# A change to a kernel

A Trainium2 kernel in Tile for eight cores. Each change is traced through the code before it is run; then its result is given, and at the end why.

## The inputs

From the reference program:

~~~python
kernel_name = 'mk_recurrent_d2_jaxref_r4_5bc175'
~~~

The reference program's inputs, by name, type and shape, before any split over the cores:

~~~text
L0_attn_x: bfloat16 [4, 1024, 256]
L0_attn_Wz: bfloat16 [256, 256]
L0_attn_bz: bfloat16 [256]
L0_attn_Wh: bfloat16 [256, 256]
L0_attn_bh: bfloat16 [256]
L0_ffn_gate_weight: bfloat16 [16, 256]
L0_ffn_e_bias: bfloat16 [16]
L0_ffn_gate_proj: bfloat16 [16, 128, 256]
L0_ffn_up_proj: bfloat16 [16, 128, 256]
L0_ffn_down_proj: bfloat16 [16, 256, 128]
L1_attn_theta: bfloat16 [16, 16]
L1_attn_W_c: bfloat16 [256, 256]
L1_attn_b_c: bfloat16 [256]
L1_ffn_router_w: bfloat16 [16, 256]
L1_ffn_correction_bias: bfloat16 [16]
L1_ffn_gate_w: bfloat16 [16, 256, 64]
L1_ffn_up_w: bfloat16 [16, 256, 64]
L1_ffn_down_w: bfloat16 [16, 64, 256]
L1_ffn_shared_gate_w: bfloat16 [512, 256]
L1_ffn_shared_up_w: bfloat16 [512, 256]
L1_ffn_shared_down_w: bfloat16 [256, 512]
~~~

## The kernel

This version passes the check below.

~~~python
from contextlib import ExitStack
import numpy as np
import concourse.bass as bass
from concourse import mybir
from concourse.libnrt import (
    PhysicalAddress,
    get_dma_mask_from_physical,
    logical_to_physical_core_id,
)
from concourse.masks import make_identity
BF = mybir.dt.bfloat16
F32 = mybir.dt.float32
I32 = mybir.dt.int32
ACT = mybir.ActivationFunctionType
OP = mybir.AluOpType
AX = mybir.AxisListType
ENG = mybir.EngineType
MESH = ("core_a", "core_b")
GROUPS = [list(range(8))]
BIG = 3.0e38
TWO_PI = 6.283185307179586
TINY = 1.0e-30
def input_shard_spec():
    return {"L0_attn_x": (MESH, "hbm", None)}
def route(arm, rank):
    node = arm.node_id_4
    lg = arm.logical - arm.logical % 8 + rank
    src = logical_to_physical_core_id(arm.logical % 128, node & 1, trn_type="TRN2")
    dst = logical_to_physical_core_id(lg % 128, node & 1, trn_type="TRN2")
    pa = PhysicalAddress.from_phys(dst, node_id=node)
    return pa, get_dma_mask_from_physical(src, dst)
def kernel(tc, ins, outs):
    nc = tc.nc
    out = outs[0]
    x_d = ins["L0_attn_x"]
    pid = nc.partition_id()
    V, A, G, P, S = nc.vector, nc.scalar, nc.gpsimd, nc.tensor, nc.sync
    masks = np.zeros((8, 9), np.float32)
    for r in range(8):
        masks[r, r - 1 if r % 2 else 8] = 1.0
    mask_d = nc.inline_tensor(masks, name="carry_mask")
    cT_d = nc.dram_tensor("combT_scratch", [3, 16, 256], BF, kind="Internal")
    def flat(name, pat):
        return ins[name][:].rearrange(pat)
    with (
        tc.tile_pool(name="w", bufs=1) as wp,
        tc.tile_pool(name="act", bufs=1) as ap,
        tc.tile_pool(name="rot", bufs=3) as rp,
        tc.tile_pool(name="small", bufs=2) as sp,
        tc.tile_pool(name="ps", bufs=2, space=bass.MemoryType.PSUM) as pp,
        ExitStack() as order,
    ):
        order.enter_context(tc.manual_schedule())
        xt = ap.tile([128, 4, 256], BF, name="xt")
        for hf in range(2):
            A.dma_start(
                out=xt[:, 2 * hf : 2 * hf + 2, :],
                in_=x_d[0, 256 * hf : 256 * hf + 256, :].rearrange("(t p) c -> p t c", p=128),
            )
        ident = wp.tile([128, 128], BF, name="ident")
        make_identity(nc, ident[:])
        nhalf = wp.tile([128, 2], F32, name="nhalf")
        G.memset(nhalf[:], -0.5)
        junk = wp.tile([128, 512], BF, name="junk")
        V.memset(junk[:], 0.0)
        tiny = wp.tile([128, 1], F32, name="tiny")
        V.memset(tiny[:], TINY)
        warm = wp.tile([128, 1], F32, name="warm")
        A.activation(warm[:], tiny[:], ACT.Sigmoid)
        hall = ap.tile([9, 256], F32, name="hall")
        V.memset(hall[:], 2.0)
        gs = wp.tile([128, 4, 8], F32, name="gs")
        V.memset(gs[:], -BIG)
        top2 = wp.tile([128, 4, 4, 8], F32, name="top2")
        V.memset(top2[:], 2.0e38)
        top4 = wp.tile([128, 4, 2, 8], F32, name="top4")
        V.memset(top4[:], 2.0e38)
        def vec2(name):
            t = wp.tile([128, 2], BF, name=name + "_b")
            with nc.allow_non_contiguous_dma(reason="bias columns"):
                G.dma_start(out=t[:], in_=ins[name][:].rearrange("(k p) -> p k", p=128))
            return t
        def row(name, n):
            t = wp.tile([128, n], BF, name=name + "_r")
            G.dma_start(out=t[:], in_=ins[name][:].unsqueeze(0).to_broadcast([128, n]))
            return t
        gwT = wp.tile([128, 2, 16], BF, name="gwT")
        wzT = wp.tile([128, 2, 256], BF, name="wzT")
        whT = wp.tile([128, 2, 256], BF, name="whT")
        gpT = wp.tile([128, 2, 2048], BF, name="gpT")
        upT = wp.tile([128, 2, 2048], BF, name="upT")
        dnT = wp.tile([128, 1, 4096], BF, name="dnT")
        gp_f = flat("L0_ffn_gate_proj", "e i h -> (e i) h")
        up_f = flat("L0_ffn_up_proj", "e i h -> (e i) h")
        dn_f = flat("L0_ffn_down_proj", "e h i -> (e h) i")
        T_ = S.dma_start_transpose
        T_(out=gwT[:], in_=ins["L0_ffn_gate_weight"][:])
        T_(out=wzT[:], in_=ins["L0_attn_Wz"][:])
        T_(out=whT[:], in_=ins["L0_attn_Wh"][:])
        def l0_weights(lo, hi, what):
            s, s2 = slice(lo, hi), slice(2 * lo, 2 * hi)
            if "g" in what:
                T_(out=gpT[:, :, s], in_=gp_f[s, :])
                T_(out=upT[:, :, s], in_=up_f[s, :])
            if "d" in what:
                T_(out=dnT[:, :, s2], in_=dn_f[s2, :])
        l0_weights(0, 512, "g")
        l0_weights(512, 1024, "g")
        l0_weights(1024, 2048, "g")
        l0_weights(0, 1024, "d")
        l0_weights(1024, 2048, "d")
        rwT = wp.tile([128, 2, 16], BF, name="rwT")
        sgT = wp.tile([128, 2, 512], BF, name="sgT")
        suT = wp.tile([128, 2, 512], BF, name="suT")
        sdT = wp.tile([128, 4, 256], BF, name="sdT")
        wcT = wp.tile([128, 2, 256], BF, name="wcT")
        gw1 = wp.tile([128, 2, 16, 64], BF, name="gw1")
        uw1 = wp.tile([128, 2, 16, 64], BF, name="uw1")
        dw1 = wp.tile([128, 8, 256], BF, name="dw1")
        T_(out=rwT[:], in_=ins["L1_ffn_router_w"][:])
        T_(out=sgT[:], in_=ins["L1_ffn_shared_gate_w"][:])
        T_(out=suT[:], in_=ins["L1_ffn_shared_up_w"][:])
        T_(out=sdT[:], in_=ins["L1_ffn_shared_down_w"][:])
        T_(out=wcT[:], in_=ins["L1_attn_W_c"][:])
        eb_r = row("L0_ffn_e_bias", 16)
        bz_b = vec2("L0_attn_bz")
        bh_b = vec2("L0_attn_bh")
        mw = wp.tile([9, 1], F32, name="mw")
        with nc.allow_non_contiguous_dma(reason="mask column"):
            G.dma_start(out=mw[:], in_=mask_d[bass.ds(pid, 1), :].rearrange("o n -> n o"))
        cb_r = row("L1_ffn_correction_bias", 16)
        bc_r = row("L1_attn_b_c", 256)
        sel16 = wp.tile([16, 16, 128], BF, name="sel16")
        V.tensor_copy(sel16[:], ident[0:16, 0:16].unsqueeze(2).to_broadcast([16, 16, 128]))
        sel64 = wp.tile([16, 16, 64], BF, name="sel64")
        def ln_stats(src, tag, mid=None):
            st = sp.tile([128, 2, 6], F32, name="st" + tag, tag="st")
            mv = sp.tile([128, 2, 2], F32, name="mv" + tag, tag="mv")
            for t in range(2):
                V.bn_stats(out=st[:, t, :], in_=src[:, t, :])
            if mid:
                mid()
            for t in range(2):
                V.bn_aggr(out=mv[:, t, :], in_=st[:, t, :])
            rs = sp.tile([128, 2], F32, name="rs" + tag, tag="rs")
            ve = sp.tile([128, 2], F32, name="ve" + tag, tag="ve")
            V.tensor_scalar(out=ve[:], in0=mv[:, :, 1], scalar1=1e-5, scalar2=None, op0=OP.add)
            G.tensor_tensor(out=rs[:], in0=ve[:], in1=nhalf[:], op=OP.pow)
            return mv, rs
        def ln_apply(src, mv, rs, tag, dve_tiles):
            nm = sp.tile([128, 2], F32, name="nmr" + tag, tag="nmr")
            V.scalar_tensor_tensor(out=nm[:], in0=mv[:, :, 0], scalar=-1.0, in1=rs[:], op0=OP.mult, op1=OP.mult)
            xn = sp.tile([128, 2, 256], BF, name="xn" + tag, tag="xn")
            for t in range(2):
                if t in dve_tiles:
                    V.tensor_scalar(
                        out=xn[:, t, :], in0=src[:, t, :], scalar1=mv[:, t, 0:1], scalar2=rs[:, t : t + 1],
                        op0=OP.subtract, op1=OP.mult,
                    )
                else:
                    A.activation(xn[:, t, :], src[:, t, :], ACT.Identity, bias=nm[:, t : t + 1], scale=rs[:, t : t + 1])
            return xn
        def ln_transpose(xn, dst, hf, tag, eng):
            pt = pp.tile([128, 2, 2, 128], BF, name="pt" + tag, tag="m")
            for t in range(2):
                for k in range(2):
                    P.transpose(out=pt[:, k, t, :], in_=xn[:, t, 128 * k : 128 * k + 128], identity=ident[:])
            (V.tensor_copy if eng == "v" else A.copy)(
                dst[:, :, 256 * hf : 256 * hf + 256], pt[:].rearrange("p k t c -> p k (t c)")
            )
        def router_logits(xnT, wT, t0, nt, layer):
            tg = "L%d%d" % (layer, t0)
            lg = pp.tile([128, nt, 16], F32, name="lg" + tg, tag="m")
            for t in range(nt):
                for k in range(2):
                    c0 = 128 * (t0 + t)
                    P.matmul(lg[:, t, :], lhsT=xnT[:, k, c0 : c0 + 128], rhs=wT[:, k, :], start=k == 0, stop=k == 1)
            sl = sp.tile([128, nt, 16], F32, name="sl" + tg, tag="sl")
            if layer == 0:
                A.activation(sl[:], lg[:], ACT.Sigmoid)
            else:
                A.activation(sl[:], lg[:], ACT.Silu, bias=tiny[:])
            return lg, sl
        def router_pick(lg, sl, bias, t0, nt, layer):
            tg = "L%d%d" % (layer, t0)
            def T(shape, nm):
                return sp.tile(shape, F32, name=nm + tg, tag=nm)
            if layer == 0:
                sc = sl
            else:
                sc = T([128, nt, 16], "sc")
                V.tensor_scalar(out=sc[:], in0=lg[:], scalar1=TINY, scalar2=None, op0=OP.add)
                V.reciprocal(out=sc[:], in_=sc[:])
                V.tensor_tensor(out=sc[:], in0=sc[:], in1=sl[:], op=OP.mult)
            sb = T([128, nt, 16], "sb")
            V.tensor_tensor(out=sb[:], in0=sc[:], in1=bias, op=OP.add)
            v = sb[:].rearrange("p t (g a b) -> p (t g) a b", g=4, a=2, b=2)
            hi = T([128, 4 * nt, 2], "hi")
            lo = T([128, 4 * nt, 2], "lo")
            V.tensor_tensor(out=hi[:], in0=v[:, :, :, 0], in1=v[:, :, :, 1], op=OP.max)
            V.tensor_tensor(out=lo[:], in0=v[:, :, :, 0], in1=v[:, :, :, 1], op=OP.min)
            c3 = T([128, 4 * nt, 3], "c3")
            V.tensor_tensor(out=c3[:, :, 0], in0=hi[:, :, 0], in1=hi[:, :, 1], op=OP.add)
            V.tensor_tensor(out=c3[:, :, 1:3], in0=hi[:], in1=lo[:], op=OP.add)
            V.tensor_reduce(
                out=gs[:, 0:nt, 0:4], in_=c3[:].rearrange("p (t g) c -> p t g c", t=nt), axis=AX.X, op=OP.max
            )
            rep = T([128, nt, 8], "rep")
            tmp = T([128, nt, 16], "tmp")
            for t in range(nt):
                V.max(out=top2[:, t, 0, :], in_=gs[:, t, :])
            for t in range(nt):
                V.match_replace(
                    out=rep[:, t, :], in_to_replace=top2[:, t, :, 0:2], in_values=gs[:, t, :], imm_value=BIG
                )
            tv = tmp[:].rearrange("p t (g a) -> p t g a", g=4)
            sv = sb[:].rearrange("p t (g a) -> p t g a", g=4)
            if layer == 0:
                gm = T([128, nt, 4], "gm")
                V.tensor_scalar(out=gm[:], in0=rep[:, :, 0:4], scalar1=1.0e38, scalar2=None, op0=OP.is_ge)
                V.tensor_tensor(out=tv, in0=sv, in1=gm[:].unsqueeze(3).to_broadcast([128, nt, 4, 4]), op=OP.mult)
            else:
                off = T([128, nt, 4], "off")
                V.tensor_scalar(
                    out=off[:], in0=rep[:, :, 0:4], scalar1=1.0e38, scalar2=-1.0e37, op0=OP.is_lt, op1=OP.mult
                )
                V.tensor_tensor(out=tv, in0=sv, in1=off[:].unsqueeze(3).to_broadcast([128, nt, 4, 4]), op=OP.add)
            rep4 = T([128, nt, 16], "rep4")
            for t in range(nt):
                V.max(out=top4[:, t, 0, :], in_=tmp[:, t, :])
            for t in range(nt):
                V.match_replace(
                    out=rep4[:, t, :], in_to_replace=top4[:, t, :, 0:4], in_values=tmp[:, t, :], imm_value=BIG
                )
            cmb = sp.tile([128, nt, 16], BF, name="cmb" + tg, tag="cmb")
            if layer == 0:
                V.scalar_tensor_tensor(out=cmb[:], in0=rep4[:], scalar=1.0e38, in1=sc[:], op0=OP.is_ge, op1=OP.mult)
                return cmb, rep4, sc
            sel = T([128, nt, 16], "sel")
            V.scalar_tensor_tensor(out=sel[:], in0=rep4[:], scalar=1.0e38, in1=sc[:], op0=OP.is_ge, op1=OP.mult)
            den = T([128, nt], "den")
            V.tensor_reduce(out=den[:], in_=sel[:], axis=AX.X, op=OP.add)
            V.tensor_scalar(out=den[:], in0=den[:], scalar1=1e-20, scalar2=None, op0=OP.add)
            V.reciprocal(out=den[:], in_=den[:])
            V.tensor_tensor(out=cmb[:], in0=sel[:], in1=den[:].unsqueeze(2).to_broadcast([128, nt, 16]), op=OP.mult)
            return cmb
        def router_send(cmb, t0, nt, layer, tag):
            tg = "L%d%d" % (layer, t0)
            n = nt * 128
            ctp = pp.tile([16, nt, 128], BF, name="ctp" + tg, tag=tag)
            for t in range(nt):
                P.transpose(out=ctp[:, t, :], in_=cmb[:, t, :], identity=ident[:])
            ct = sp.tile([16, n], BF, name="ct" + tg, tag="ct")
            A.copy(ct[:], ctp[:].rearrange("e t c -> e (t c)"))
            if layer == 0:
                cb = rp.tile([128, 16, 256], BF, name="cb01", tag="cb0", bufs=2)
                S.dma_start(out=cT_d[2], in_=ct[:, 256:512])
                for i in range(2):
                    e = slice(8 * i, 8 * i + 8)
                    S.dma_start(out=cb[:, e, :], in_=cT_d[2, e, :].unsqueeze(0).to_broadcast([128, 8, 256]))
                return ct, cb
            if t0:
                return ct
            S.dma_start(out=cT_d[t0 // 2], in_=ct[:])
            cb = rp.tile([128, 8, 256], BF, name="cb1" + tg, tag="cb1", bufs=2)
            pr = cT_d[t0 // 2].rearrange("(j two) c -> two j c", two=2)
            for i in range(2):
                S.dma_start(out=cb[64 * i : 64 * i + 64], in_=pr[i].unsqueeze(0).to_broadcast([64, 8, 256]))
            return cb
        cbA = rp.tile([128, 16, 256], BF, name="cb00", tag="cb0", bufs=2)
        def cb_spread(j):
            pb = pp.tile([128, 2, 256], F32, name="pb", tag="m")
            for e in range(2):
                P.matmul(pb[:, e, :], lhsT=sel16[:, 2 * j + e, :], rhs=ct0[:, 0:256], start=True, stop=True)
            A.copy(cbA[:, 2 * j : 2 * j + 2, :], pb[:])
        def spread_combine(j):
            pb = pp.tile([128, 2, 256], F32, name="pb1", tag="m")
            for e in range(2):
                q = 2 * j + e
                P.matmul(
                    pb[:, e, :], lhsT=sel64[:, 2 * q : 2 * q + 2, :].rearrange("p a b -> p (a b)"), rhs=ct1[:],
                    start=True, stop=True,
                )
            hw = hws[1, 1, j]
            V.tensor_tensor(out=hw[:], in0=hw[:], in1=pb[:], op=OP.mult)
        xnT = ap.tile([128, 2, 512], BF, name="xnT")
        x1 = ap.tile([128, 4, 256], F32, name="x1")
        xn1T = ap.tile([128, 2, 512], BF, name="xn1T")
        cb1 = [None, None]
        ys = {}
        hws = {}
        gus = {}
        def gate_up(L, hf, j):
            gate_mm(L, hf, j)
            gate_act(L, hf, j)
        def gate_mm(L, hf, j):
            hs = slice(256 * hf, 256 * hf + 256)
            gu = pp.tile([128, 2, 2, 256], F32, name="gu%d" % L, tag="gu")
            for d, ws in ((0, (gpT, gw1, sgT)), (1, (upT, uw1, suT))):
                for e in range(2):
                    for k in range(2):
                        if L == 0:
                            c0 = 128 * (2 * j + e)
                            lhsT = ws[0][:, k, c0 : c0 + 128]
                        elif j < 4:
                            e0 = 4 * j + 2 * e
                            lhsT = ws[1][:, k, e0 : e0 + 2, :].rearrange("p e h -> p (e h)")
                        else:
                            c0 = 256 * (j - 4) + 128 * e
                            lhsT = ws[2][:, k, c0 : c0 + 128]
                        P.matmul(
                            gu[:, d, e, :], lhsT=lhsT, rhs=(xnT if L == 0 else xn1T)[:, k, hs], start=k == 0, stop=k == 1
                        )
            gus[L, hf, j] = gu
        def gate_act(L, hf, j):
            gu = gus[L, hf, j]
            sg = rp.tile([128, 2, 256], BF, name="sg", tag="sg")
            A.activation(sg[:], gu[:, 0], ACT.Silu)
            hw = rp.tile([128, 2, 256], BF, name="hw", tag="hw", bufs=12)
            V.tensor_tensor(out=hw[:], in0=sg[:], in1=gu[:, 1], op=OP.mult)
            hws[L, hf, j] = hw
        def combine(L, hf, j, eng):
            hw = hws[L, hf, j]
            cb = (cb0 if L == 0 else cb1)[hf]
            eng.tensor_tensor(out=hw[:], in0=hw[:], in1=cb[:, 2 * j : 2 * j + 2, :], op=OP.mult)
        def down(L, hf, j, first=False, last=False):
            if first:
                ys[L, hf] = pp.tile([128, 2, 256], F32, name="y%d_%d" % (L, hf), tag="y")
            y, hw = ys[L, hf], hws[L, hf, j]
            for e in range(2):
                if L == 0:
                    rhs = dnT[:, 0, 256 * (2 * j + e) : 256 * (2 * j + e) + 256]
                else:
                    rhs = dw1[:, 2 * j + e, :] if j < 4 else sdT[:, 2 * (j - 4) + e, :]
                for t in range(2):
                    P.matmul(
                        y[:, t, :], lhsT=hw[:, e, 128 * t : 128 * t + 128], rhs=rhs,
                        start=first and e == 0 and t == 0, stop=last and e == 1 and t == 1, skip_group_check=True,
                    )
        def cdown(L, hf, j, first=False, last=False, eng=None):
            combine(L, hf, j, eng or G)
            down(L, hf, j, first, last)
        xh = [xt[:, 0:2, :], xt[:, 2:4, :]]
        wu = pp.tile([128, 2, 512], F32, name="wu", tag="gu")
        def keep_warm(dst, n):
            for _ in range(n):
                P.matmul(dst, lhsT=ident[:], rhs=junk[:], start=True, stop=True)
        keep_warm(wu[:, 0, :], 14)
        stA = ln_stats(xh[0], "a0")
        xns = []
        stB = ln_stats(xh[1], "a1", mid=lambda: xns.append(ln_apply(xh[0], *stA, "a0", (0,))))
        ln_transpose(xns[0], xnT, 0, "a0", "v")
        gate_mm(0, 0, 0)
        ln_transpose(ln_apply(xh[1], *stB, "a1", (0,)), xnT, 1, "a1", "v")
        th_b = wp.tile([128, 2], BF, name="th_b")
        with nc.allow_non_contiguous_dma(reason="theta columns"):
            G.dma_start(
                out=th_b[:],
                in_=ins["L1_attn_theta"][:].rearrange("h d -> (h d)").rearrange("(k p) -> p k", p=128),
            )
        ebf = wp.tile([128, 4, 16], F32, name="ebf")
        hbz = wp.tile([128, 2], F32, name="hbz")
        hbh = wp.tile([128, 2], F32, name="hbh")
        bh2 = wp.tile([128, 2], F32, name="bh2")
        t1 = ap.tile([128, 2, 512], F32, name="t1")
        wh2 = wp.tile([128, 2, 256], BF, name="wh2")
        G.tensor_copy(ebf[:], eb_r[:].unsqueeze(1).to_broadcast([128, 4, 16]))
        G.tensor_scalar(out=hbz[:], in0=bz_b[:], scalar1=0.5, scalar2=None, op0=OP.mult)
        G.tensor_scalar(out=hbh[:], in0=bh_b[:], scalar1=0.5, scalar2=None, op0=OP.mult)
        G.tensor_scalar(out=bh2[:], in0=bh_b[:], scalar1=2.0, scalar2=1.0, op0=OP.mult, op1=OP.add)
        V.tensor_scalar(out=wh2[:], in0=whT[:], scalar1=2.0, scalar2=None, op0=OP.mult)
        lg0, sl0 = router_logits(xnT, gwT, 0, 4, 0)
        tt = ap.tile([128, 2, 512], F32, name="tt")
        ts = ap.tile([128, 2, 512], F32, name="ts")
        aa = ap.tile([128, 2, 512], F32, name="aa")
        bb = ap.tile([128, 2, 512], F32, name="bb")
        hh = ap.tile([128, 2, 512], F32, name="hh")
        pres = []
        for hk in range(2):
            cs = slice(128 * hk, 128 * hk + 128)
            kz = pp.tile([128, 512], F32, name="kz%d" % hk, tag="y")
            for k in range(2):
                P.matmul(kz[:], lhsT=wzT[:, k, cs], rhs=xnT[:, k, :], start=k == 0, stop=k == 1)
            pre = pp.tile([128, 512], F32, name="pre%d" % hk, tag="m")
            for k in range(2):
                P.matmul(pre[:], lhsT=wh2[:, k, cs], rhs=xnT[:, k, :], start=k == 0, stop=k == 1)
            A.activation(tt[:, hk, :], kz[:], ACT.Tanh, bias=hbz[:, hk : hk + 1], scale=0.5)
            A.activation(ts[:, hk, :], pre[:], ACT.Tanh, bias=hbh[:, hk : hk + 1], scale=0.25)
            pres.append(pre)
            G.tensor_scalar(out=aa[:, hk, :], in0=tt[:, hk, :], scalar1=-0.5, scalar2=0.5, op0=OP.mult, op1=OP.add)
            G.tensor_scalar(out=t1[:, hk, :], in0=tt[:, hk, :], scalar1=1.0, scalar2=1.0, op0=OP.mult, op1=OP.add)
            G.tensor_scalar(out=ts[:, hk, :], in0=ts[:, hk, :], scalar1=1.0, scalar2=1.0, op0=OP.mult, op1=OP.add)
        A.activation(warm[:], tiny[:], ACT.Silu)
        cmb0, sel0, sc0 = router_pick(lg0, sl0, ebf[:], 0, 4, 0)
        def gru_bits(hk):
            V.scalar_tensor_tensor(
                out=ts[:, hk, :], in0=pres[hk][:], scalar=bh2[:, hk : hk + 1], in1=ts[:, hk, :], op0=OP.add, op1=OP.max
            )
            G.tensor_tensor(out=bb[:, hk, :], in0=ts[:, hk, :], in1=t1[:, hk, :], op=OP.mult)
        def gru_scan(hk, dst, init):
            V.tensor_tensor_scan(out=dst[:, hk, :], data0=aa[:, hk, :], data1=bb[:, hk, :], initial=init, op0=OP.mult, op1=OP.add)
        def l1_weights():
            for t, n in ((gw1, "L1_ffn_gate_w"), (uw1, "L1_ffn_up_w")):
                for k in range(2):
                    S.dma_start(out=t[:, k], in_=ins[n][:, 128 * k : 128 * k + 128, :].rearrange("e p h -> p e h"))
            S.dma_start(out=dw1[:], in_=flat("L1_ffn_down_w", "e h c -> (e h) c").rearrange("(j p) c -> p j c", p=128))
        identf = wp.tile([128, 128], F32, name="identf")
        G.tensor_copy(identf[:], ident[:])
        G.tensor_copy(sel64[:], ident[0:16, 0:16].unsqueeze(2).to_broadcast([16, 16, 64]))
        cbf = wp.tile([128, 2, 16], F32, name="cbf")
        G.tensor_copy(cbf[:], cb_r[:].unsqueeze(1).to_broadcast([128, 2, 16]))
        def half_angle(src, shape, nm):
            ni = rp.tile(shape, I32, name="ni" + nm, tag="ni%d" % len(shape), bufs=2)
            V.tensor_scalar(out=ni[:], in0=src, scalar1=1.0 / TWO_PI, scalar2=None, op0=OP.mult)
            rr = rp.tile(shape, F32, name="rr" + nm, tag="rr%d" % len(shape), bufs=2)
            V.scalar_tensor_tensor(out=rr[:], in0=ni[:], scalar=-TWO_PI, in1=src, op0=OP.mult, op1=OP.add)
            return rr
        def sin_sq(rr):
            A.activation(rr[:], rr[:], ACT.Sin, scale=0.5)
            A.activation(rr[:], rr[:], ACT.Square)
        ctn = ap.tile([128, 2], F32, name="ctn")
        ctp_ = ap.tile([128, 2], F32, name="ctp_")
        pT = ap.tile([128, 2, 512], BF, name="pT")
        def cos_theta():
            rr = half_angle(th_b[:], [128, 2], "th")
            sin_sq(rr)
            V.tensor_scalar(out=ctp_[:], in0=rr[:], scalar1=-2.0, scalar2=1.0, op0=OP.mult, op1=OP.add)
            V.tensor_scalar(out=ctn[:], in0=ctp_[:], scalar1=-2.0, scalar2=None, op0=OP.mult)
        def project(rr, hf):
            sin_sq(rr)
            for k in range(2):
                A.activation(
                    pT[:, k, 256 * hf : 256 * hf + 256], rr[:, k, :], ACT.Identity,
                    scale=ctn[:, k : k + 1], bias=ctp_[:, k : k + 1],
                )
        hb = ap.tile([128, 2, 512], BF, name="hb")
        hts = [None, None]
        def h_tokens(hf):
            hT = pp.tile([128, 2, 256], BF, name="hT%d" % hf, tag="m")
            for t in range(2):
                for hk in range(2):
                    c0 = 256 * hf + 128 * t
                    P.transpose(out=hT[:, t, 128 * hk : 128 * hk + 128], in_=hb[:, hk, c0 : c0 + 128], identity=ident[:])
            hts[hf] = rp.tile([128, 2, 256], BF, name="hts", tag="hts", bufs=2)
            A.mul(hts[hf][:], hT[:], 0.25)
        def residual0(hf):
            g0 = rp.tile([128, 2, 256], BF, name="gate0", tag="gate0", bufs=2)
            for t in range(2):
                A.activation(g0[:, t, :], ys[0, hf][:, t, :], ACT.Silu, scale=rden[:, 2 * hf + t : 2 * hf + t + 1])
            x1h = x1[:, 2 * hf : 2 * hf + 2, :]
            V.tensor_tensor(out=g0[:], in0=g0[:], in1=hts[hf][:], op=OP.mult)
            V.tensor_tensor(out=x1h, in0=g0[:], in1=xh[hf], op=OP.add)
            return x1h
        hend = ap.tile([128, 2], F32, name="hend")
        hrow = ap.tile([1, 256], F32, name="hrow")
        init = ap.tile([128, 2], F32, name="init")
        pO = ap.tile([128, 2, 512], BF, name="pO")
        vO = ap.tile([128, 4, 256], BF, name="vO")
        xg = ap.tile([128, 7, 4, 256], BF, name="xg")
        rden = ap.tile([128, 4], F32, name="rden")
        gru_bits(0)
        gru_bits(1)
        gate_act(0, 0, 0)
        gate_mm(0, 0, 1)
        ct0, cbB = router_send(cmb0, 0, 4, 0, "y")
        gate_act(0, 0, 1)
        wu2 = pp.tile([128, 512], F32, name="wu2", tag="y")
        keep_warm(wu2[:], 4)
        cb0 = [cbA, cbB]
        l1_weights()
        cb_spread(0)
        keep_warm(wu2[:], 3)
        gru_scan(0, hh, 2.0)
        gate_up(0, 0, 2)
        cb_spread(1)
        cb_spread(2)
        keep_warm(wu2[:], 1)
        cb_spread(3)
        gru_scan(1, hh, 2.0)
        V.tensor_copy(hend[:], hh[:, :, 511])
        gate_up(0, 0, 3)
        hrow_p = pp.tile([1, 2, 128], F32, name="hrow_p", tag="m")
        for hk in range(2):
            P.matmul(hrow_p[:, hk, :], lhsT=hend[:, hk : hk + 1], rhs=identf[:], start=True, stop=True)
        A.copy(hrow[:], hrow_p[:].rearrange("o k c -> o (k c)"))
        cb_spread(4)
        cb_spread(5)
        cdown(0, 0, 0, first=True)
        V.scalar_tensor_tensor(out=sel0[:], in0=sel0[:], scalar=1.0e38, in1=sc0[:], op0=OP.is_ge, op1=OP.mult)
        gate_up(0, 0, 4)
        V.tensor_reduce(out=rden[:], in_=sel0[:], axis=AX.X, op=OP.add)
        combine(0, 0, 1, G)
        combine(0, 0, 2, G)
        cos_theta()
        bc_h = wp.tile([128, 2, 256], BF, name="bc_h")
        V.tensor_copy(bc_h[:, 0, :], bc_r[:])
        V.tensor_scalar(out=bc_h[:, 1, :], in0=bc_r[:], scalar1=0.5, scalar2=None, op0=OP.mult)
        with tc.collective(replica_groups=GROUPS, shared_outs=[hall[0:8, :]], sems=1) as cc:
            (recv,) = cc.sems
            inc = cc.remote_dma_broadcast_einops(hall[0:8, :], hrow[:], remote_sem=recv, repeat="R p f -> S (R p) f")
            cc.wait_inc(recv, inc, acquire=[hall[0:8, :]])
        order.close()
        order.enter_context(tc.manual_schedule(engines={ENG.PE, ENG.SP, ENG.Activation}))
        cb_spread(6)
        cb_spread(7)
        down(0, 0, 1)
        gate_up(0, 0, 5)
        V.tensor_scalar(out=rden[:], in0=rden[:], scalar1=1e-20, scalar2=None, op0=OP.add)
        down(0, 0, 2)
        gate_up(0, 0, 6)
        V.reciprocal(out=rden[:], in_=rden[:])
        cdown(0, 0, 3, eng=V)
        gate_up(0, 0, 7)
        cdown(0, 0, 4)
        gate_up(0, 1, 0)
        cdown(0, 0, 5)
        gate_up(0, 1, 1)
        init_p = pp.tile([128, 2], F32, name="init_p", tag="m")
        for hk in range(2):
            P.matmul(init_p[:, hk : hk + 1], lhsT=hall[:, 128 * hk : 128 * hk + 128], rhs=mw[:], start=True, stop=True)
        V.tensor_copy(init[:], init_p[:])
        V.tensor_copy(pO[:, 0, 0:1], init[:, 0:1])
        V.tensor_copy(vO[:, 0, 0:1], init[:, 0:1])
        gru_scan(0, hb, init[:, 0:1])
        gru_scan(1, hb, init[:, 1:2])
        cdown(0, 0, 6, eng=V)
        cdown(0, 0, 7, last=True)
        gate_up(0, 1, 2)
        gate_up(0, 1, 3)
        h_tokens(0)
        x1A = residual0(0)
        st = ln_stats(x1A, "b0")
        cdown(0, 1, 0, first=True)
        gate_up(0, 1, 4)
        cdown(0, 1, 1)
        xn = ln_apply(x1A, *st, "b0", (0,))
        gate_up(0, 1, 5)
        cdown(0, 1, 2, eng=V)
        h_tokens(1)
        gate_up(0, 1, 6)
        cdown(0, 1, 3)
        cdown(0, 1, 4)
        gate_up(0, 1, 7)
        ln_transpose(xn, xn1T, 0, "b0", "a")
        cdown(0, 1, 5, eng=V)
        lgA, slA = router_logits(xn1T, rwT, 0, 2, 1)
        cdown(0, 1, 6)
        order.close()
        order.enter_context(tc.manual_schedule(engines={ENG.PE, ENG.SP}))
        g1 = ap.tile([128, 4, 256], F32, name="g1")
        bx = ap.tile([128, 4, 256], F32, name="bx")
        def gate1(hf):
            s = slice(2 * hf, 2 * hf + 2)
            y = ys[1, hf][:]
            if hf == 0:
                A.activation(g1[:, s, :], y, ACT.Silu)
            else:
                A.activation(g1[:, s, :], y, ACT.Tanh, scale=0.5)
                V.scalar_tensor_tensor(out=g1[:, s, :], in0=g1[:, s, :], scalar=1.0, in1=y, op0=OP.add, op1=OP.mult)
            G.tensor_tensor(
                out=bx[:, s, :], in0=g1[:, s, :], in1=bc_h[:, hf, :].unsqueeze(1).to_broadcast([128, 2, 256]), op=OP.mult
            )
            G.tensor_tensor(out=bx[:, s, :], in0=bx[:, s, :], in1=x1[:, s, :], op=OP.add)
        vv = ap.tile([128, 4, 256], BF, name="vv")
        def values(kp):
            vp = pp.tile([128, 2, 256], F32, name="vp", tag="m")
            for t in range(2):
                c0 = 256 * kp + 128 * t
                for k in range(2):
                    P.matmul(vp[:, t, :], lhsT=pT[:, k, c0 : c0 + 128], rhs=wcT[:, k, :], start=k == 0, stop=k == 1)
            A.copy(vv[:, 2 * kp : 2 * kp + 2, :], vp[:])
        gate_up(1, 0, 4)
        cdown(0, 1, 7, last=True)
        x1B = residual0(1)
        st = ln_stats(x1B, "b1")
        xn = ln_apply(x1B, *st, "b1", (0,))
        gate_up(1, 0, 5)
        gate_up(1, 0, 0)
        down(1, 0, 4, first=True)
        gate_up(1, 0, 1)
        down(1, 0, 5)
        ln_transpose(xn, xn1T, 1, "b1", "v")
        rrA = half_angle(xn1T[:, :, 0:256], [128, 2, 256], "xA")
        cmbA = router_pick(lgA, slA, cbf[:], 0, 2, 1)
        gate_up(1, 0, 2)
        project(rrA, 0)
        gate_up(1, 0, 3)
        lgB, slB = router_logits(xn1T, rwT, 2, 2, 1)
        gate_up(1, 1, 4)
        cb1[0] = router_send(cmbA, 0, 2, 1, "m")
        values(0)
        rrB = half_angle(xn1T[:, :, 256:512], [128, 2, 256], "xB")
        project(rrB, 1)
        gate_up(1, 1, 5)
        cmbB = router_pick(lgB, slB, cbf[:], 2, 2, 1)
        gate_up(1, 1, 0)
        for j in range(4):
            combine(1, 0, j, V)
        down(1, 1, 4, first=True)
        gate_up(1, 1, 1)
        down(1, 1, 5)
        gate_up(1, 1, 2)
        ct1 = router_send(cmbB, 2, 2, 1, "m")
        order.close()
        order.enter_context(tc.manual_schedule(engines={ENG.PE, ENG.SP, ENG.Activation}))
        values(1)
        with tc.collective(replica_groups=GROUPS, shared_outs=[pO[:], vO[:]], sems=2, alternate_barrier_sems=True) as cc:
            for arm in tc.SwitchCoreId([ENG.Pool], n=256):
                pa, mask = route(arm, (arm.logical % 8) ^ 1)
                cc.remote_dma(
                    pO[:], pT[:], remote_sem=cc.sems[0], pid=pa.pnc, routing_id=pa.rid, dma_engine_mask=mask
                )
                cc.remote_dma(
                    vO[:], vv[:], remote_sem=cc.sems[1], pid=pa.pnc, routing_id=pa.rid, dma_engine_mask=mask
                )
                cc.wait_inc(cc.sems[0], bin(mask).count("1"), acquire=[pO[:]])
                cc.wait_inc(cc.sems[1], bin(mask).count("1"), acquire=[vO[:]])
        gate_up(1, 1, 3)
        spread_combine(0)
        spread_combine(1)
        for j in range(4):
            down(1, 0, j, last=j == 3)
        gate1(0)
        A.activation(warm[:], tiny[:], ACT.Exp)
        xo = ap.tile([128, 4, 256], BF, name="xo")
        def scores(qt):
            qs = slice(128 * qt, 128 * qt + 128)
            ss = pp.tile([128, 2, 512], F32, name="ss", tag="gu")
            for i, src in enumerate((pT, pO)):
                for k in range(2):
                    P.matmul(ss[:, i, :], lhsT=pT[:, k, qs], rhs=src[:, k, :], start=k == 0, stop=k == 1)
            mx = sp.tile([128, 1], F32, name="mx", tag="mx")
            V.tensor_reduce(out=mx[:], in_=ss[:].rearrange("p a c -> p (a c)"), axis=AX.X, op=OP.max)
            nm = sp.tile([128, 1], F32, name="nm", tag="nm")
            A.mul(nm[:], mx[:], -0.25)
            pe = rp.tile([128, 8, 128], BF, name="pe", tag="pe", bufs=2)
            sm = sp.tile([128, 1], F32, name="sm", tag="sm")
            A.activation(
                pe[:].rearrange("p a c -> p (a c)"), ss[:].rearrange("p a c -> p (a c)"), ACT.Exp,
                bias=nm[:], scale=0.25, accum_out=sm[:],
            )
            return pe, sm
        def flip(qt, pe, sm):
            pt = pp.tile([128, 8, 128], BF, name="ptp", tag="m")
            for kt in range(8):
                P.transpose(out=pt[:, kt, :], in_=pe[:, kt, :], identity=ident[:])
            pts = rp.tile([128, 8, 128], BF, name="pts", tag="pts", bufs=2)
            V.tensor_copy(pts[:, 0:4, :], pt[:, 0:4, :])
            A.copy(pts[:, 4:8, :], pt[:, 4:8, :])
            ri = sp.tile([128, 1], F32, name="ri", tag="ri")
            if qt >= 2:
                V.tensor_scalar(out=sm[:], in0=sm[:], scalar1=2.0, scalar2=None, op0=OP.mult)
            V.reciprocal(out=ri[:], in_=sm[:])
            return pts, ri
        def weigh(qt, pts, ri):
            o = pp.tile([128, 256], F32, name="o", tag="y")
            for kt in range(8):
                P.matmul(o[:], lhsT=pts[:, kt, :], rhs=(vv if kt < 4 else vO)[:, kt % 4, :], start=kt == 0, stop=kt == 7)
            on = rp.tile([128, 256], F32, name="on", tag="on", bufs=2)
            V.scalar_tensor_tensor(out=on[:], in0=o[:], scalar=ri[:], in1=g1[:, qt, :], op0=OP.mult, op1=OP.mult)
            V.tensor_tensor(out=xo[:, qt, :], in0=on[:], in1=bx[:, qt, :], op=OP.add)
        V.tensor_copy(xg[:, 0, 0, 0:1], pO[:, 0, 0:1])
        with tc.collective(replica_groups=GROUPS, shared_outs=[xg[:]], sems=4, alternate_barrier_sems=True) as cc:
            spread_combine(2)
            sc = [scores(0)]
            spread_combine(3)
            sc.append(scores(1))
            for j in range(4):
                down(1, 1, j, last=j == 3)
            gate1(1)
            fl = flip(0, *sc[0])
            for qt in range(4):
                if qt + 2 < 4:
                    sc.append(scores(qt + 2))
                nxt = flip(qt + 1, *sc[qt + 1]) if qt < 3 else None
                weigh(qt, *fl)
                fl = nxt
            of = out[:].rearrange("b s c -> (b s) c").rearrange("(r q p) c -> p r q c", r=8, q=4, p=128)
            for arm in tc.SwitchCoreId([ENG.Pool, ENG.SP], n=256):
                rank = arm.logical % 8
                if rank == 0:
                    cc.wait_entry_barrier(synchronizes=[xg[:]])
                    total = 0
                    base = arm.logical
                    for r in range(1, 8):
                        node = arm.node_id_4
                        src = logical_to_physical_core_id((base + r) % 128, node & 1, trn_type="TRN2")
                        dst = logical_to_physical_core_id(base % 128, node & 1, trn_type="TRN2")
                        total += bin(get_dma_mask_from_physical(src, dst)).count("1")
                    for qt in range(4):
                        cc.wait_inc(cc.sems[qt], total, acquire=[xg[:, :, qt, :]])
                        S.dma_start(out=of[:, 0, qt], in_=xo[:, qt, :])
                        S.dma_start(out=of[:, 1:8, qt], in_=xg[:, :, qt, :])
                else:
                    pa, mask = route(arm, 0)
                    for qt in range(4):
                        cc.remote_dma(
                            xg[:, rank - 1, qt, :], xo[:, qt, :], remote_sem=cc.sems[qt],
                            pid=pa.pnc, routing_id=pa.rid, dma_engine_mask=mask,
                        )
~~~

## The check

Each version is built for the chip and then run in the instruction-level simulator with its race detector on. The run must end, and the outputs must be finite and agree with the reference within bounds. A version can fail by a data race, a semaphore race, a deadlock, NaN or inf, wrong values, a read of memory that it has not written, or a refusal by the build. The simulator fills memory that was never written with NaN and refuses most reads of bytes that still belong to an earlier tile. Tile gives a tile its slot at its first write; tiles of one tag take their slots in the order in which the code first writes them, while other ready work may be reordered; a deadlock over slots is found when the kernel is built.

## Change 1, to the kernel above

~~~diff
--- before.py
+++ after.py
@@ -549,18 +549,20 @@
         order.enter_context(tc.manual_schedule(engines={ENG.PE, ENG.SP}))
         g1 = ap.tile([128, 4, 256], F32, name="g1")
         bx = ap.tile([128, 4, 256], F32, name="bx")
-        def gate1(hf):
+        def gate1_bias(hf):
             s = slice(2 * hf, 2 * hf + 2)
-            y = ys[1, hf][:]
-            if hf == 0:
-                A.activation(g1[:, s, :], y, ACT.Silu)
-            else:
-                A.activation(g1[:, s, :], y, ACT.Tanh, scale=0.5)
-                V.scalar_tensor_tensor(out=g1[:, s, :], in0=g1[:, s, :], scalar=1.0, in1=y, op0=OP.add, op1=OP.mult)
             G.tensor_tensor(
                 out=bx[:, s, :], in0=g1[:, s, :], in1=bc_h[:, hf, :].unsqueeze(1).to_broadcast([128, 2, 256]), op=OP.mult
             )
             G.tensor_tensor(out=bx[:, s, :], in0=bx[:, s, :], in1=x1[:, s, :], op=OP.add)
+        def gate1_act():
+            A.activation(g1[:, 2:4, :], ys[1, 1][:], ACT.Tanh, scale=0.5)
+        def gate1_rest():
+            s = slice(2, 4)
+            V.scalar_tensor_tensor(
+                out=g1[:, s, :], in0=g1[:, s, :], scalar=1.0, in1=ys[1, 1][:], op0=OP.add, op1=OP.mult
+            )
+            gate1_bias(1)
         vv = ap.tile([128, 4, 256], BF, name="vv")
         def values(kp):
             vp = pp.tile([128, 2, 256], F32, name="vp", tag="m")
@@ -620,7 +622,8 @@
         spread_combine(1)
         for j in range(4):
             down(1, 0, j, last=j == 3)
-        gate1(0)
+        A.activation(g1[:, 0:2, :], ys[1, 0][:], ACT.Silu)
+        gate1_bias(0)
         A.activation(warm[:], tiny[:], ACT.Exp)
         xo = ap.tile([128, 4, 256], BF, name="xo")
         def scores(qt):
@@ -656,25 +659,36 @@
             o = pp.tile([128, 256], F32, name="o", tag="y")
             for kt in range(8):
                 P.matmul(o[:], lhsT=pts[:, kt, :], rhs=(vv if kt < 4 else vO)[:, kt % 4, :], start=kt == 0, stop=kt == 7)
+            return o
+        def finish_tile(qt, o, fl):
+            ri = fl[1]
             on = rp.tile([128, 256], F32, name="on", tag="on", bufs=2)
             V.scalar_tensor_tensor(out=on[:], in0=o[:], scalar=ri[:], in1=g1[:, qt, :], op0=OP.mult, op1=OP.mult)
             V.tensor_tensor(out=xo[:, qt, :], in0=on[:], in1=bx[:, qt, :], op=OP.add)
         V.tensor_copy(xg[:, 0, 0, 0:1], pO[:, 0, 0:1])
+        order.close()
+        order.enter_context(tc.manual_schedule(engines={ENG.PE, ENG.SP, ENG.Activation, ENG.DVE}))
         with tc.collective(replica_groups=GROUPS, shared_outs=[xg[:]], sems=4, alternate_barrier_sems=True) as cc:
             spread_combine(2)
-            sc = [scores(0)]
             spread_combine(3)
-            sc.append(scores(1))
+            s0 = scores(0)
+            s1 = scores(1)
             for j in range(4):
                 down(1, 1, j, last=j == 3)
-            gate1(1)
-            fl = flip(0, *sc[0])
-            for qt in range(4):
-                if qt + 2 < 4:
-                    sc.append(scores(qt + 2))
-                nxt = flip(qt + 1, *sc[qt + 1]) if qt < 3 else None
-                weigh(qt, *fl)
-                fl = nxt
+            f0 = flip(0, *s0)
+            gate1_act()
+            s2 = scores(2)
+            f1 = flip(1, *s1)
+            s3 = scores(3)
+            gate1_rest()
+            w0 = weigh(0, *f0)
+            f2 = flip(2, *s2)
+            finish_tile(0, w0, f0)
+            w1 = weigh(1, *f1)
+            f3 = flip(3, *s3)
+            finish_tile(1, w1, f1)
+            finish_tile(2, weigh(2, *f2), f2)
+            finish_tile(3, weigh(3, *f3), f3)
             of = out[:].rearrange("b s c -> (b s) c").rearrange("(r q p) c -> p r q c", r=8, q=4, p=128)
             for arm in tc.SwitchCoreId([ENG.Pool, ENG.SP], n=256):
                 rank = arm.logical % 8
~~~

### Trace

1. The diff, hunk by hunk.
 - Hunk 1 splits `gate1` into `gate1_bias(hf)` (two Pool ops on `bx`), `gate1_act()` (ACT Tanh of `ys[1, 1]` into `g1[:, 2:4]`) and `gate1_rest()` (DVE op, then `gate1_bias(1)`). It touches `g1`, `bx`, and a PSUM tile of tag "y".
 - Hunk 2 replaces `gate1(0)` by the Silu written inline plus `gate1_bias(0)`.
 - Hunk 3 cuts `weigh` in two: `weigh` keeps the matmuls into `o` (tag "y") and returns it; `finish_tile(qt, o, fl)` does the two DVE ops that read `o`, `ri`, `g1`, `bx` and write `on` and `xo`.
 - Same hunk: `order.close()` and a new `manual_schedule` with PE, SP, Activation and now `ENG.DVE`, opened before the last collective.
 - Same hunk: the loop over `qt` is unrolled in a new order, with `spread_combine(3)` moved ahead of `scores(0)`. Tags involved: "gu" (`ss`), "m" (`pb1`, `ptp`), "y" (`o`), "mx", "nm", "sm", "ri" (pool `sp`), "pe", "pts", "on" (pool `rp`).

2. Hunk 1 and 2, values. Half 0: `A.activation(g1[:, 0:2, :], ys[1, 0][:], ACT.Silu)` is the old hf == 0 branch with s = 0:2, and `gate1_bias(0)` follows it. Half 1: Tanh with scale 0.5, then (tanh + 1)·y on DVE, then bias with `bc_h[:, 1, :]`, which holds the halved bias. The missing factor 0.5 is still supplied by `sm * 2.0` for `qt >= 2` in `flip`. Are all names bound before use? `ys[1, 1]` is set by the earlier `down(1, 1, 4, first=True)`, and `gate1_act` is called after `down(1, 1, j, last=j == 3)`. Pool reads only SBUF here (`g1`, `bc_h`, `bx`, `x1`). The arithmetic is unchanged.

3. PSUM tag "y", two slots of one bank. Live at entry: `ys[1, 0]`, whose last reader is the inline Silu, and `ys[1, 1]`, whose last reader is the DVE op in `gate1_rest`. The first `o` (w0) takes the slot of `ys[1, 0]`. The second `o` (w1) needs `ys[1, 1]` freed: `gate1_rest()` stands before w0, so it is freed. The third `o` (tile 2) needs the first freed: `finish_tile(0, w0, f0)` stands before `w1`. The fourth needs `w1`'s tile, freed by `finish_tile(1, w1, f1)`. Tag "y" turns over in order.

4. PSUM tag "gu", two slots of two banks (`ss` is 2·512·4 = 4 KiB). `scores(2)` reuses the slot of `scores(0)`, whose last readers are the max on DVE and the Exp on ACT; both are written in the code before `scores(2)`. `scores(3)` likewise follows `scores(1)`. No trouble.

5. PSUM tag "m". Order of first writes: `pb1` (2), `pb1` (3), then `ptp` for f0, f1, f2, f3. `ptp` 0 needs `pb1` (2) released by the DVE multiply of `spread_combine(2)`, which comes earlier on DVE. `ptp` 2 needs both copies of flip(0), earlier on DVE and ACT. This holds too.

6. Tags "pe" and "sm", two slots each. `scores(2)` writes `pe`2 and `sm`2: `pe`0 is last read by the transposes of flip(0), and `sm`0 by `V.reciprocal(out=ri[:], in_=sm[:])` of flip(0); flip(0) stands before `s2 = scores(2)`. For index 3, `f1 = flip(1, *s1)` stands before `s3 = scores(3)`. Tag "pts": flip(2) writes `pts`2 into the slot of `pts`0, whose last reader is the matmuls of `w0 = weigh(0, *f0)`, one line earlier. flip(3) follows `w1`. All of these close by code order.

7. Tag "ri". The line is `ri = sp.tile([128, 1], F32, name="ri", tag="ri")`, and `sp` is `tc.tile_pool(name="small", bufs=2)`, so there are two slots. First writes in code order: `ri`0 in f0, `ri`1 in f1, `ri`2 in f2, `ri`3 in f3. Who last reads `ri`0? It was `weigh(0)`; it is now `finish_tile`, through `ri = fl[1]` and `scalar=ri[:]`.
 Is that read before the write of `ri`2? The code reads:
 `w0 = weigh(0, *f0)` / `f2 = flip(2, *s2)` / `finish_tile(0, w0, f0)`.
 The reciprocal that first writes `ri`2 lies inside flip(2), ahead of `finish_tile(0, …)`. At that point slot A holds `ri`0, unread by its consumer, and slot B holds `ri`1, whose consumer is `finish_tile(1, w1, f1)`, later still. No slot is free.

8. Can the reader run first regardless? The writer `V.reciprocal` and the reader `V.scalar_tensor_tensor` are both on DVE. The new `manual_schedule(engines={ENG.PE, ENG.SP, ENG.Activation, ENG.DVE})` fixes DVE to code order, and the section stays open over this whole stretch. The reciprocal of flip(2) therefore needs slot A; slot A is released only after `finish_tile(0)`'s DVE op; that op stands behind the reciprocal on the same in-order queue. That is a cycle on every schedule.
 In the old loop, the order was flip(1), weigh(0), flip(2), weigh(1), with the `ri` reader inside `weigh`, so `ri`0 was read before `ri`2 was written.

9. Does the same hit again? `f3 = flip(3, *s3)` stands before `finish_tile(1, w1, f1)`, so `ri`3 against `ri`1 has the same shape. Tag "on" (bufs=2) lives only inside `finish_tile`, so it is not involved.

10. The remaining places. The collective's waits and sends are untouched; `xo[:, qt, :]` is still written once for each `qt` before the `remote_dma` or store reads it. ACT order copy, Tanh, `nm`, Exp has no backward wait: Tanh needs only `down(1, 1, 3)` on PE, which precedes. `V.tensor_copy(xg[:, 0, 0, 0:1], pO[:, 0, 0:1])` stays ahead of the collective.

11. Weighing. The values, PSUM tags and the other SBUF tags hold. Tag "ri" has two slots and three simultaneously live tiles, in a DVE order that the manual section pins. The cycle does not depend on timing and arises when slots are assigned, so it should be met before anything is simulated. The forecast is a slot deadlock found at build, on the first write of the third `ri`.

Verdict before the run: it deadlocks (chance of passing: 4 in 100).

### Result

The version deadlocked.

~~~text
concourse.bass_interp.DeadlockException: Deadlock detected!
Tile ri_2309 (needed by I-2311, InstReciprocal from kernel.py::656) is waiting for a slot of tag 'ri' (without tag= or offset=, a tile's tag is its name) of pool 'small' (bufs=2); all of that tag's slots are held by ri_2244, ri_2271.
Tile o_2342 (needed by I-2343, InstMatmult from kernel.py::661) is waiting for a slot of tag 'y' of pool 'ps' (bufs=2); all of that tag's slots are held by o_2288, o_2315.
If the tiles on a line above must be live at the same time, raise bufs= for their tag or give some of them another tag.
Core 0, ins I-2313, InstTensorScalarPtr from kernel.py::666 deadlocked waiting for instruction I-2311, InstReciprocal from kernel.py::656 to start in instruction I-2313
Core 0, ins I-2314, InstTensorTensor from kernel.py::667 deadlocked waiting for instruction I-2313, InstTensorScalarPtr from kernel.py::666 to complete in instruction I-2314
Core 0, ins I-2334, InstTensorCopy from kernel.py::651 deadlocked waiting for instruction I-2314, InstTensorTensor from kernel.py::667 to start in instruction I-2334
Core 0, ins I-2335, InstTensorCopy from kernel.py::652 deadlocked waiting for instruction I-2334, InstTensorCopy from kernel.py::651 to complete in instruction I-2335
Core 0, ins I-2337, InstTensorScalarPtr from kernel.py::655 deadlocked waiting for instruction I-2334, InstTensorCopy from kernel.py::651 to start in instruction I-2337
Core 0, ins I-2338, InstReciprocal from kernel.py::656 deadlocked waiting for instruction I-2337, InstTensorScalarPtr from kernel.py::655 to complete in instruction I-2338
Core 0, ins I-2338, InstReciprocal from kernel.py::656 deadlocked waiting for instruction I-2311, InstReciprocal from kernel.py::656 to start in instruction I-2338
Core 0, ins I-2340, InstTensorScalarPtr from kernel.py::666 deadlocked waiting for instruction I-2338, InstReciprocal from kernel.py::656 to start in instruction I-2340
[cut]
~~~

## Trying a fix

Steps 7 to 9 found it: ri_2309 is flip(2)'s ri, ri_2244 and ri_2271 those of flips 0 and 1; I-2313 at 666, the freeing read, queues behind I-2311. The o_2342 line follows from it. Three slots cover each overlap and keep the new order.

~~~diff
--- before.py
+++ after.py
@@ -651,5 +651,5 @@
             V.tensor_copy(pts[:, 0:4, :], pt[:, 0:4, :])
             A.copy(pts[:, 4:8, :], pt[:, 4:8, :])
-            ri = sp.tile([128, 1], F32, name="ri", tag="ri")
+            ri = sp.tile([128, 1], F32, name="ri", tag="ri", bufs=3)
             if qt >= 2:
                 V.tensor_scalar(out=sm[:], in0=sm[:], scalar1=2.0, scalar2=None, op0=OP.mult)
~~~

The third ri gets a slot of its own, so finish_tile(0) runs and frees the first slot before flip(3) asks for one. Its read also frees o_2288 for o_2342. The extra slot holds 4 bytes of data per partition before padding, a small SBUF risk. Tags y, m, gu, pts, pe and sm turn over in code order. What remains is a second fault hidden behind the deadlock, which seems unlikely. Chance of passing: 93 in 100.

The patched version passed the check.

The run confirms that three slots of `ri` let the last section be ordered and pass the check; two deadlocked in the run before, and the patched version was not run on a chip. The patch cures the fault and adds no order: the fourth `ri` waits only for a read already ahead of it on DVE. It gives up one more slot of pool `small` and no part of the change. Another place to mend would be the calls, `finish_tile(0, w0, f0)` ahead of `f2` and `finish_tile(1, w1, f1)` ahead of `f3`, at the cost of part of the new order; that was not run.

## Why change 1 failed

The rule comes from the check's text and the message: a tile of a full tag waits at its first write until an earlier tile of that tag is released. On an engine held to code order, that release must not stand behind the write. In the passing kernel the reader of `ri` stood inside `weigh`, and `weigh(0)` was called before flip(2), so two slots sufficed.

On a chip. The build stops while the instructions are being ordered, so no program exists and nothing reaches a chip.

The trace in hindsight. Steps 7 and 8 decided it, and both hold. The message confirms the tag, the pool and the queue order. Of step 9's second instance, flip(3) against `finish_tile(1)`, it shows only the queue-order half, I-2340 waiting for I-2338 to start; no slot line names a fourth `ri`. The patched version has neither instance: with three slots, `finish_tile(0)` releases one before `f3` needs it. Step 3's account of tag "y" holds for the code order, and the run agrees, since nothing in that tag was altered.

To carry over. When a change moves a tile's last reader into a later helper and pins that engine to code order, count, for each tag the helper still reads, the tiles whose first writes stand ahead of that reader, starting with the tile that it reads, and compare with the tag's `bufs`. Here `finish_tile(0)` and `finish_tile(1)` each give three for `ri`, one more than the two slots and just what the patch provides.
